# A change to a kernel

A Trainium2 kernel in raw Bass. Each change is traced through the code before it is run; then its result is given, and at the end why.

## The inputs

The reference program's inputs, by name, type and shape:

~~~text
x: float32 [2, 512, 128]
ctx_768: float32 [2, 154, 96]
mask_1x1xSxS2_bk0: bool [1, 1, 512, 154]
L0_xattn_ln_gamma: float32 [128]
L0_xattn_ln_beta: float32 [128]
L0_xattn_Wq: float32 [128, 1024]
L0_xattn_Wkv: float32 [96, 2048]
L0_xattn_Wo: float32 [1024, 128]
L0_xattn_bo: float32 [128]
L0_ffn_gate_w: float32 [8, 128]
L0_ffn_up_w: float32 [8, 128, 128]
L0_ffn_up_b: float32 [8, 128]
L0_ffn_down_w: float32 [8, 128, 128]
L0_ffn_down_b: float32 [8, 128]
L0_ffn_sh_up_w: float32 [128, 128]
L0_ffn_sh_up_b: float32 [128]
L0_ffn_sh_down_w: float32 [128, 128]
L0_ffn_sh_down_b: float32 [128]
L1_xattn_Wq: float32 [128, 512]
L1_xattn_Wk: float32 [96, 512]
L1_xattn_Wv: float32 [96, 512]
L1_xattn_Wo: float32 [512, 128]
L1_xattn_bo: float32 [128]
L1_ffn_Wq: float32 [128, 128]
L1_ffn_Wk: float32 [128, 128]
L1_ffn_Wv: float32 [128, 128]
L1_ffn_Wo: float32 [128, 128]
L1_ffn_g1: float32 [128]
L1_ffn_b1: float32 [128]
L1_ffn_g2: float32 [128]
L1_ffn_b2: float32 [128]
L1_ffn_Wg: float32 [128, 8]
L1_ffn_W1: float32 [8, 128, 64]
L1_ffn_W2: float32 [8, 64, 128]
~~~

## The kernel

This version passes the check below. Parts that the changes do not touch are left out, as marked.

~~~python
# ... lines 1 to 3 stand in the diff
F32 = mybir.dt.float32
BF16 = mybir.dt.bfloat16
U32 = mybir.dt.uint32
ALU = mybir.AluOpType
ACT = mybir.ActivationFunctionType
AX = mybir.AxisListType
P = 128
EPS = 1e-5
BLOCKED = -float(2.0 ** 100)
def build(nc, t, out, stop=4):
    B, S, D = t["x"].shape
    _, T, C = t["ctx_768"].shape
    QT = S // P
    R = T - P
    STRIP = 32
    G4 = 4
    DH = 64
    H0 = t["L0_xattn_Wq"].shape[1] // DH
    H1 = t["L1_xattn_Wq"].shape[1] // DH
    E = t["L0_ffn_up_w"].shape[0]
    HS, DS = 16, 8
    XSCALE = float(DH) ** -0.5
    SSCALE = float(DS) ** -0.5
    EH = t["L1_ffn_W1"].shape[2]
    CHUNKS = [(c, min(P, G4 * T - c), list(range(c // T, (min(c + P, G4 * T) - 1) // T + 1)))
              for c in range(0, G4 * T, P)]
    BLOCKS = [(k, h) for k, (_, _, hs) in enumerate(CHUNKS) for h in hs]
    FIRST = [BLOCKS.index((k, hs[0])) for k, (_, _, hs) in enumerate(CHUNKS)]
    assert (B, S, D, DH, QT) == (2, 512, 128, 64, 4) and R <= STRIP and HS * DS == D and 2 * EH == P
    ctx = ExitStack()
    with ctx:
        def sb(name, shape, dt=F32):
            return ctx.enter_context(nc.sbuf_tensor(name, shape, dt))
        def sem(name):
            return ctx.enter_context(nc.semaphore(name))
# ... lines 39 to 49 left out
        OT_ = sb("OT", [P, (H0 // 2 + 1) * S])
        xh = sb("xh", [P, B, QT, D])
        xT = sb("xT", [P, B, S])
        ident = sb("ident", [P, P])
        identb = sb("identb", [P, P], BF16)
        rows = sb("rows", [16, P])
# ... lines 56 to 61 stand in the diff
        rstd = sb("rstd", [P, B, QT])
        v2 = sb("v2", [P, B, QT])
        r2 = sb("r2", [P, B, QT])
        ctxm = m.take(B * C).rearrange("p (b c) -> p b c", b=B)
        ctxr = m.take(B * C).rearrange("p (b c) -> p b c", b=B)[0:STRIP]
        ctxT = m.take(B * G4 * T).rearrange("p (b r k) -> p b r k", b=B, r=G4)
        masku = m.take(QT * T // 4, mybir.dt.uint8).rearrange("p (q k) -> p q k", q=QT)
        maskb = m.take(QT * T // 2, BF16).rearrange("p (q k) -> p q k", q=QT)
        Wqk = m.take(2 * D).rearrange("p (i d) -> p i d", i=2)
        maskf = OT_[:, 0:QT * T].rearrange("p (q k) -> p q k", q=QT)
        allow = sb("allow", [P, QT, 4])
        own = sb("own", [P, len(BLOCKS)])
        class Layer:
            pass
        xa = []
# ... lines 77 to 103 left out
        mx = sb("mx", [P, 2, QT, G4])
        nm = sb("nm", [P, 2, QT, G4])
# ... lines 106 to 117 left out
        ex = sb("ex", [P, B, QT, E])
# ... lines 119 to 153 left out
        W = {k: sem(f"ld_{k}") for k in ("x", "ctx", "rows", "mask", "Wq0", "Wk0", "Wv0", "Wo0", "bo", "gate",
                                         "upw", "dnw", "Wq1", "Wk1", "Wv1", "Wo1", "Wg", "Ws", "W1", "W2")}
        ident_ready = sem("ident_ready")
        consts = sem("consts")
# ... lines 158 to 160 left out
        nm_ready = sem("nm_ready")
# ... lines 162 to 166 left out
        mask_ready = sem("mask_ready")
        mp_ready = sem("mp_ready")
        lg_ready = sem("lg_ready")
        ex_ready = sem("ex_ready")
# ... lines 171 to 184 left out
        units = [[(b, g) for b in range(B) for g in range(H // G4)] for H in (H0, H1, HS)]
# ... lines 186 to 188 left out
        before = [0, len(units[0]), len(units[0]) + len(units[1])]
        def filled(eng, key):
            ring, buf, turn = at[key]
            eng.wait_ge(FULL[ring][buf], turn + 1)
            return RING[ring][buf]
        def freed(key):
            ring, buf, _ = at[key]
            return FREE[ring][buf]
        def taken(eng, key):
            eng.wait_ge(freed(key), at[key][2] + 1)
# ... lines 199 to 203 left out
        def _(pe):
            mm = nc.tensor.matmul
            tr = nc.tensor.transpose
            def claim(ring, key):
                buf, turn = uses[ring] % 2, uses[ring] // 2
                uses[ring] += 1
                assert key not in at, key
                at[key] = (ring, buf, turn)
                if turn:
                    pe.wait_ge(FREE[ring][buf], turn)
                return RING[ring][buf]
            def full(key):
                return FULL[at[key][0]][at[key][1]]
            def xt(stage, b):
                pe.wait_ge(xh_ready, stage * B + b + 1)
                ps = claim("C", ("xT", stage, b))
                for q in range(QT):
                    last = tr(ps[:, q * P:(q + 1) * P], xh[:, b, q, :], ident[:, :])
                last.then_inc(full(("xT", stage, b)), 1)
# ... lines 223 to 237 left out
            def weightsT(a):
                n = a.n
                pe.wait_ge(W[f"Wq{n}"], 16)
                for c0 in range(0, a.H // 2, 4):
# ... lines 242 to 244 left out
                    last.then_inc(full(("wqT", n, c0)), 1)
            def keysT(a):
                n = a.n
                pe.wait_ge(W[f"Wk{n}"], 16)
                pe.wait_ge(ctx_ready, 1)
                pe.wait_ge(ctx_pads, n + 1)
                for c in range(a.H // 2):
                    ps = claim("C", ("kT", n, c))
                    mm(ps[:, 0:B * T].rearrange("p (b k) -> p b k", b=B), a.Wk[:, c * P:(c + 1) * P],
                       ctxT[:, :, 0, :], start=True, stop=True).then_inc(full(("kT", n, c)), 1)
            def keys(a, h):
                n, c = a.n, h // 2
                taken(pe, ("wqT", n, c // 4 * 4))
                taken(pe, ("kT", n, c))
                if n == 0 and h == 0:
                    pe.wait_ge(kt_pads, 1)
# ... lines 261 to 301 stand in the diff
                        ps = claim("TTCTC"[k], ("pt", n, u, k))
                        for q in range(QT):
                            last = tr(ps[0:size, q * P:(q + 1) * P], Pq[:, q, c0:c0 + size], ident[:, :])
                        last.then_inc(full(("pt", n, u, k)), 1)
                def values(u, q):
                    b, g = uu[u]
                    if q == 0:
                        if n == 0 and u == 0:
                            pe.wait_ge(consts, 2)
# ... lines 311 to 320 left out
                    last.then_inc(full(("pv", n, u, q)), 1)
                def outT(u):
                    taken(pe, ("pv", n, u, QT - 1))
                    for c in range(2):
# ... lines 325 to 327 left out
                        last.then_inc(full(("oT", n, u, c)), 1)
                def project(u):
                    b, g = uu[u]
                    pe.wait_ge(W[f"Wo{n}"], 16)
                    taken(pe, ("oT", n, u, 1))
                    ps = claim("C", ("proj", n, b))
                    for q in range(QT):
                        for c in range(a.H // 2):
# ... lines 336 to 358 stand in the diff
                    weightsT(xa[1])
                    keysT(xa[1])
                outT(len(uu) - 1)
# ... lines 362 to 365 left out
            def ffn(n):
                for b in range(B):
                    xt(1 + 3 * n, b)
                    taken(pe, ("xT", 1 + 3 * n, b))
                    if n == 0:
                        taken(pe, "gateT")
                        pe.wait_ge(W["upw"], 32)
                    else:
                        pe.wait_ge(W["Wg"], 16)
                        pe.wait_ge(W["W1"], 16)
# ... lines 376 to 379 left out
                    last.then_inc(full(("gate", n, b)), 1)
                    ups = E + 1 if n == 0 else E // 2
                    for e in range(ups):
                        ps = claim("T", ("up", n, b, e))
# ... lines 384 to 390 stand in the diff
                    ps = claim("C", ("cT", n, b))
                    for q in range(QT):
                        last = tr(ps[0:3 * E, q * 64:(q + 1) * 64].bitcast(BF16),
                                  cparts[:, b, q, :, :].rearrange("p a e -> p (a e)"), identb[:, :])
                    last.then_inc(full(("cT", n, b)), 1)
                    if n == 0:
# ... lines 397 to 399 left out
                        last.then_inc(full(("combT", b)), 1)
                        if b == 0:
                            pe.wait_ge(consts, 3)
                def weights(b, e):
# ... lines 404 to 411 left out
                    last.then_inc(full(("cb", n, b, e)), 1)
                def downs(b, q):
# ... lines 414 to 430 left out
                    if q == QT - 1:
                        last.then_inc(full(("dn", n, b)), 1)
# ... lines 433 to 440 left out
                for q in range(QT):
                    downs(0, q)
# ... lines 443 to 448 stand in the diff
                pe.wait_ge(wqk_ready, 4)
                xt(3, b)
                taken(pe, ("xT", 3, b))
                for i in range(2):
                    ps = claim("C", ("qk", b, i))
                    mm(ps[:, :], Wqk[:, i, :], xT[:, b, :],
                       start=True, stop=True).then_inc(full(("qk", b, i)), 1)
# ... lines 456 to 459 left out
                last.then_inc(full(("vs", b)), 1)
            def self_attention():
# ... lines 462 to 484 left out
                def maxima(u):
                    pe.wait_ge(mp_ready, u + 1)
                    ps = claim("T", ("smT", u))
                    for q in range(QT):
                        last = tr(ps[0:8, q * 64:(q + 1) * 64].bitcast(BF16),
                                  mparts[:, u % 2, q, :, :].rearrange("p a h -> p (a h)"), identb[:, :])
                    last.then_inc(full(("smT", u)), 1)
# ... lines 492 to 516 left out
                for u in range(len(uu)):
# ... lines 518 to 521 left out
                    for kt in range(QT):
                        for j in range(G4):
                            h = G4 * g + j
                            ps = claim("T", ("sst", u, kt, j))
                            mm(ps[:, :], stackk[b][:, h, kt * P:(kt + 1) * P], stackq[b][:, h // 2, :],
                               start=True, stop=True).then_inc(full(("sst", u, kt, j)), 1)
# ... lines 528 to 545 left out
                row_project(B - 1)
            context()
            weightsT(xa[0])
# ... lines 549 to 555 stand in the diff
            cross(xa[1], ahead=AHEAD)
            self_attention()
            ffn(1)
        @block.scalar
        def _(act):
            A = nc.scalar
            cp = A.copy
            def xt(stage, b):
                ps = filled(act, ("xT", stage, b))
                if stage in (0, 3, 4):
                    c = {0: 0, 3: 2, 4: 4}[stage]
                    if (stage, b) == (0, 0):
                        taken(act, "cols")
                    A.activation(xT[:, b, :], ps[:, :], ACT.Identity, bias=cols[:, c + 1:c + 2],
                                 scale=cols[:, c:c + 1]).then_inc(freed(("xT", stage, b)), 1)
                else:
                    cp(xT[:, b, :], ps[:, :]).then_inc(freed(("xT", stage, b)), 1)
            def keysT(a):
                for c in range(0, a.H // 2, 2):
                    ps = filled(act, ("kT", a.n, c))
                    for i in range(2):
                        r = slice(DH * i, DH * (i + 1))
                        last = cp(a.KT[r, 2 * c + i, :, :].rearrange("p b k -> p (b k)"), ps[r, 0:B * T])
                    last.then_inc(freed(("kT", a.n, c)), 1)
            def keys(a, h):
# ... lines 581 to 599 stand in the diff
                act.wait_ge(vpads_ready, b + 1)
                cp(VS[b][:, :, :, 0:DS], ps[:, :].rearrange("p (q h d) -> p q h d", q=QT, h=HS))\
                    .then_inc(freed(("vs", b)), 1)
            def cross(a, ahead=None):
                n, uu = a.n, units[a.n]
                def outT(u):
                    b, g = uu[u]
                    for c in range(2):
                        ps = filled(act, ("oT", n, u, c))
                        cp(OT[:, 2 * g + c, :], ps[:, :]).then_inc(freed(("oT", n, u, c)), 1)
                def exponentials(u, q0, q1):
                    if u == len(uu):
                        return
                    if uu[u][1] == 0 and q0 == 0:
                        xt(2 * n, uu[u][0])
                    for q in range(q0, q1):
                        ps = filled(act, ("s", n, u, q))
                        act.wait_ge(nm_ready, QT * (n * len(units[0]) + u) + q + 1)
                        for j in range(G4):
                            c = 512 * (j // 2) + T * (j % 2)
# ... lines 620 to 626 stand in the diff
                        ps = filled(act, ("pt", n, u, k))
                        cp(PT[0:size, k, :], ps[0:size, :]).then_inc(freed(("pt", n, u, k)), 1)
                    exponentials(u + 1, 0, 2)
# ... lines 630 to 637 left out
                if n == 0:
                    for h in (0, 2):
                        keys(xa[1], h)
# ... lines 641 to 648 stand in the diff
                            A.activation(hidden(b)[:, e, :], ps[:, :], ACT.Silu, bias=cols[:, 6 + e:7 + e])\
                                .then_inc(freed(("up", n, b, e)), 1)
                        else:
# ... lines 652 to 658 stand in the diff
                    if n == 0:
                        ps = filled(act, ("combT", b))
                        cp(combT[:, b, :], ps[0:E, :]).then_inc(freed(("combT", b)), 1)
# ... lines 662 to 664 left out
            def self_attention():
                uu, G = units[2], HS // G4
                def maxima(u):
                    ps = filled(act, ("smT", u))
                    if u >= 2:
                        act.wait_ge(mrow_ready, 16 * 4 * (u - 1))
                    cp(mT[:, u % 2, :], ps[0:8, 0:256].bitcast(BF16)).then_inc(freed(("smT", u)), 1)
                def back(u):
                    ps = filled(act, ("spv", u))
                    cp(OS[:, u % 2, :], ps[:, :]).then_inc(freed(("spv", u)), 1)
                def row_outT(b):
                    ps = filled(act, ("onT", b))
                    cp(OT[:, b, :], ps[:, :]).then_inc(freed(("onT", b)), 1)
                maxima(0)
                self_in(1)
                for u in range(len(uu)):
# ... lines 681 to 683 left out
                    for kt in range(QT):
# ... lines 685 to 689 left out
                        for j in range(G4):
                            ps = filled(act, ("sst", u, kt, j))
                            A.activation(PT[:, 4 * kt + j, :], ps[:, :], ACT.Exp, scale=SSCALE)\
                                .then_inc(freed(("sst", u, kt, j)), 1)
# ... lines 694 to 699 left out
            act.dma_start(ctxm[:, :, :], t["ctx_768"][:, 0:P, :].rearrange("b k c -> k b c")).then_inc(W["ctx"], 16)
            act.dma_start(ctxr[0:R, :, :], t["ctx_768"][:, P:T, :].rearrange("b k c -> k b c")).then_inc(W["ctx"], 16)
            act.dma_start(xa[0].Wk[0:C, :], t["L0_xattn_Wkv"][:, 0:H0 * DH]).then_inc(W["Wk0"], 16)
            act.dma_start(xa[0].Wv[0:C, :], t["L0_xattn_Wkv"][:, H0 * DH:2 * H0 * DH]).then_inc(W["Wv0"], 16)
            ps = filled(act, "ctxT")
            rows_ = ps[0:C, 0:B * T].rearrange("c (b k) -> c b k", b=B)
            cp(ctxT[0:C, :, 0, :], rows_).then_inc(ctx_ready, 1)
            cp(ctxT[0:C, :, 1:G4, :], rows_.unsqueeze(2).broadcast_to([C, B, G4 - 1, T])).then_inc(freed("ctxT"), 1)
# ... lines 708 to 714 stand in the diff
            cp(gateT[:, :], ps[:, 0:E]).then_inc(freed("gateT"), 1)
            cross(xa[0])
            ffn(0)
# ... lines 718 to 721 left out
        def _(dve):
            V = nc.vector
            tt = V.tensor_tensor
            def seq(ins):
                link(dve, "dve", ins)
            def statistics(stage, b):
                src = y if stage == 4 else x
                if stage == 0:
                    dve.wait_ge(W["x"], 16 * (b + 1))
                for q in range(QT):
                    ins = V.bn_stats(stats[:, b, q, :], src[:, b, q, :])
                seq(ins)
                for q in range(QT):
                    ins = V.bn_aggr(mv[:, b, q, :], stats[:, b, q, :])
                ins.then_inc(stats_ready, 1)
            def normalise(stage, b):
                src = y if stage == 4 else x
                dve.wait_ge(rstd_ready, B * stage + b + 1)
                r = r2 if stage == 0 else rstd
                for q in range(QT):
                    dst = y if stage == 3 else xh
                    ins = V.tensor_scalar(dst[:, b, q, :], src[:, b, q, :], mv[:, b, q, 0:1], r[:, b, q:q + 1],
                                          ALU.subtract, ALU.mult)
                if stage == 3:
                    seq(ins)
                    ins = tt(xh[:, b, :, :], y[:, b, :, :],
                             r2[:, b, :].unsqueeze(2).broadcast_to([P, QT, D]), ALU.mult)
                ins.then_inc(xh_ready, 1)
            def norm(stage, b):
                statistics(stage, b)
                normalise(stage, b)
            def weightsT(a):
                for c0 in range(0, a.H // 2, 4):
                    ps = filled(dve, ("wqT", a.n, c0))
                    V.tensor_copy(a.WqT[:, c0:c0 + 4, :].rearrange("p c k -> p (c k)"), ps[:, :])\
                        .then_inc(freed(("wqT", a.n, c0)), 1)
            def keysT(a):
                for c in range(1, a.H // 2, 2):
                    ps = filled(dve, ("kT", a.n, c))
                    for i in range(2):
                        r = slice(DH * i, DH * (i + 1))
                        ins = V.tensor_copy(a.KT[r, 2 * c + i, :, :].rearrange("p b k -> p (b k)"), ps[r, 0:B * T])
                    ins.then_inc(freed(("kT", a.n, c)), 1)
            def keys(a, h):
# ... lines 766 to 782 stand in the diff
                seq(V.tensor_copy(hi, m))
                seq(tt(r, m, hi, ALU.subtract))
                V.tensor_copy(lo, r).then_inc(mp_ready, 1)
            def self_in(b):
                for i in range(2):
# ... lines 788 to 791 left out
                    V.tensor_copy(p1, ps[:, :]).then_inc(part_ready, 1)
                    dve.wait_ge(part_ready, 3 * (2 * b + i) + 1)
                    tt(qkr[:, i, :], ps[:, :], p1, ALU.subtract).then_inc(freed(("qk", b, i)), 1)
                    taken(dve, ("qk", b, i))
# ... lines 796 to 813 stand in the diff
                    z = rz[:, u % 2, q, :]
                    seq(V.reciprocal(z, v[:, :, DH]))
                    if n == 0:
                        seq(tt(z, z, allow[:, q, 2:3].broadcast_to([P, G4]), ALU.add))
                    tt(Ou[:, u % 2, q, :].rearrange("p (h d) -> p h d", h=G4), v[:, :, 0:DH],
                       z.unsqueeze(2).broadcast_to([P, G4, DH]), ALU.mult).then_inc(freed(("pv", n, u, q)), 1)
                def project(b):
                    dve.wait_ge(xb_ready, B * 2 * n + b + 1)
                    ps = filled(dve, ("proj", n, b))
                    row = x[:, b, :, :].rearrange("p q d -> p (q d)")
# ... lines 824 to 845 stand in the diff
                        normalise(2 * n + 1, uu[u - 1][0])
                if n == 0:
                    weightsT(xa[1])
# ... lines 849 to 853 left out
            def gate(n, b):
                l, e_, m, z = lg[:, b, :, :], ex[:, b, :, :], g1[:, b, :, 0:1], g1[:, b, :, 1:2]
                wide = [P, QT, E]
                ps = filled(dve, ("gate", n, b))
                V.tensor_copy(l.rearrange("p q e -> p (q e)"), ps[:, 0:QT * E]).then_inc(freed(("gate", n, b)), 1)
                taken(dve, ("gate", n, b))
                seq(V.tensor_reduce(g1[:, b, :, 0], l, AX.X, ALU.max))
                tt(e_, l, m.broadcast_to(wide), ALU.subtract).then_inc(lg_ready, 1)
                dve.wait_ge(ex_ready, B * n + b + 1)
                if n == 0:
                    seq(V.tensor_reduce(g1[:, b, :, 1], e_, AX.X, ALU.add))
                    seq(V.reciprocal(g1[:, b, :, 1], g1[:, b, :, 1]))
                    seq(tt(e_, e_, z.broadcast_to(wide), ALU.mult))
                    ranked = ex
                else:
                    ranked = lg
                for q in range(QT):
                    seq(V.max(top[:, b, q, :], ranked[:, b, q, :]))
                    seq(V.max_index(topi[:, b, q, :], top[:, b, q, :], ranked[:, b, q, :]))
                seq(V.tensor_copy(topf[:, b, :, :], topi[:, b, :, :]))
                if n == 0 and b == 0:
                    dve.wait_ge(consts, 3)
                for k in range(2):
                    ins = tt(oh[:, b, :, k, :], iota[:, :].unsqueeze(1).broadcast_to(wide),
                             topf[:, b, :, k:k + 1].broadcast_to(wide), ALU.is_equal)
                    seq(ins)
                seq(tt(oh[:, b, :, 0, :], oh[:, b, :, 0, :], oh[:, b, :, 1, :], ALU.add))
                c = comb[:, b, :, :]
                seq(tt(c, e_, oh[:, b, :, 0, :], ALU.mult))
                seq(V.tensor_reduce(g1[:, b, :, 2], c, AX.X, ALU.add))
                if n == 0:
                    seq(V.tensor_scalar(g1[:, b, :, 2], g1[:, b, :, 2], 1e-20, None, ALU.add))
                seq(V.reciprocal(g1[:, b, :, 3], g1[:, b, :, 2]))
                ins = tt(c, c, g1[:, b, :, 3:4].broadcast_to(wide), ALU.mult)
                seq(ins)
                p1, p2, p3 = (cparts[:, b, :, k, :] for k in range(3))
                r = cr[:, b, :, :]
                seq(V.tensor_copy(p1, c))
                seq(tt(r, c, p1, ALU.subtract))
                seq(V.tensor_copy(p2, r))
                tt(p3, r, p2, ALU.subtract).then_inc(cparts_ready, 1)
            def ffn(n):
# ... lines 896 to 898 left out
                for b in range(B):
                    for e in range(spread):
# ... lines 901 to 905 left out
                        tt(h, h, ps[:, :], ALU.mult).then_inc(freed(("cb", n, b, e)), 1)
                        if n == 0 and b == 0 and e % 4 == 3:
                            keys(xa[1], 5 + 2 * (e // 4))
                for b in range(B):
                    dve.wait_ge(xb_ready, B * (1 + 2 * n) + b + 1)
                    ps = filled(dve, ("dn", n, b))
                    row = x[:, b, :, :].rearrange("p q d -> p (q d)")
# ... lines 913 to 919 stand in the diff
                def maxima(count):
                    for _ in range(count):
                        u, k = next(pairs, (None, None))
                        if u is None:
                            return
                        ps = filled(dve, ("ss", u, k))
                        j = 2 * (k % 2)
                        V.tensor_reduce(mx[:, u % 2, k // 2, j:j + 2], ps[:, :].rearrange("p (i k) -> p i k", i=2),
                                        AX.X, ALU.max).then_inc(freed(("ss", u, k)), 1)
                        if k == 7:
                            taken(dve, ("ss", u, 7))
                            parts(u)
                def back(u):
# ... lines 933 to 937 left out
                    tt(On[:, :, G4 * g:G4 * (g + 1), :], v[:, :, :, 0:DS],
                       z.unsqueeze(3).broadcast_to([P, QT, G4, DS]), ALU.mult).then_inc(freed(("sO", u)), 1)
                def row_project(b):
                    ps = filled(dve, ("sproj", b))
                    row = y[:, b, :, :].rearrange("p q d -> p (q d)")
                    tt(row, ps[:, :], row, ALU.add).then_inc(freed(("sproj", b)), 1)
# ... lines 944 to 947 left out
                for u in range(len(uu)):
# ... lines 949 to 955 left out
                    maxima(3)
                back(len(uu) - 1)
                row_project(B - 1)
# ... lines 959 to 979 stand in the diff
            self_attention()
            ffn(1)
        @block.gpsimd
        def _(pool):
            G = nc.gpsimd
            def seq(ins):
                link(pool, "pool", ins)
# ... lines 987 to 993 left out
            seq(G.memset(ctxT[C:P, :, :, :], 0.0))
            seq(G.memset(xa[0].Wk[C:P, :], 0.0))
# ... lines 996 to 1001 stand in the diff
                for base, sign in ((c0 - T * h, 1), (T * (h + 1) - 1 - c0, -1)):
                    seq(G.affine_select(out=own[:, i:i + 1], in_=own[:, i:i + 1], compare_op=ALU.is_ge, fill=0.0,
                                        base=base, pattern=[[0, 1]], channel_multiplier=sign))
            G.memset(v2[:, :, :], 0.0).then_inc(consts, 1)
            pool.wait_ge(consts, 1)
# ... lines 1007 to 1009 left out
            ones(xa[0]).then_inc(consts, 1)
            pool.wait_ge(consts, 2)
            def norm(stage, b):
                pool.wait_ge(stats_ready, B * stage + b + 1)
                half = mhalf[:, 0:QT]
                twice = stage in (0, 3)
                seq(G.tensor_scalar(ve[:, b, :], mv[:, b, :, 1], EPS, None, ALU.add))
                ins = G.tensor_tensor(rstd[:, b, :], ve[:, b, :], half, ALU.pow)
                if twice:
                    seq(ins)
                    seq(G.tensor_tensor(v2[:, b, :], mv[:, b, :, 1], rstd[:, b, :], ALU.mult))
                    seq(G.tensor_tensor(v2[:, b, :], v2[:, b, :], rstd[:, b, :], ALU.mult))
                    seq(G.tensor_scalar(v2[:, b, :], v2[:, b, :], EPS, None, ALU.add))
                    ins = G.tensor_tensor(r2[:, b, :], v2[:, b, :], half, ALU.pow)
                    if stage == 0:
# ... lines 1025 to 1030 stand in the diff
                    pool.wait_ge(W["bo"], 48)
                o = x[:, b, :, :]
                G.tensor_tensor(o, o, bo[:, stage, :].unsqueeze(1).broadcast_to([P, QT, D]), ALU.add)\
                    .then_inc(xb_ready, 1)
            def expert_selections():
# ... lines 1036 to 1042 left out
                G.tensor_copy(iota[:, :], iotai[:, :]).then_inc(consts, 1)
                pool.wait_ge(consts, 3)
# ... lines 1045 to 1050 left out
            G.memset(xa[1].KT[0:DH, 1:H1:2, :, :], 0.0).then_inc(ctx_pads, 1)
# ... lines 1052 to 1056 left out
            pool.wait_ge(W["Ws"], 64)
            for i in range(2):
                for par in range(2):
                    G.tensor_copy(Wqk[:, i, 64 * par:64 * (par + 1)].rearrange("p (d c) -> p c d", d=DS),
# ... lines 1061 to 1070 stand in the diff
                for par in range(2):
                    r = slice(32 + 64 * par, 64 + 64 * par)
                    seq(G.memset(stackk[b][r, par:HS:2, :], -1.0))
# ... lines 1074 to 1083 left out
            seq(G.memset(VS[1][:, :, :, DS:STRIP], 0.0))
            G.memset(VS[1][:, :, :, DS:DS + 1], 1.0).then_inc(vpads_ready, 1)
            for b in range(B):
# ... lines 1087 to 1101 stand in the diff
                load(rows[i:i + 1, :], row(t[k]), "rows")
            load(rows[6:14, :], t["L0_ffn_up_b"], "rows")
            load(rows[14:15, :], row(t["L0_ffn_sh_up_b"]), "rows")
            load(gwr[:, :], t["L0_ffn_gate_w"], "gate")
# ... lines 1106 to 1181 left out
~~~

## The check

Each version is built for the chip and then run in the instruction-level simulator with its race detector on. The run must end, and the outputs must be finite and agree with the reference within bounds. A version can fail by a data race, a semaphore race, a deadlock, NaN or inf, wrong values, a read of memory that it has not written, or a refusal by the build. The simulator fills memory that was never written with NaN and refuses most reads of bytes that still belong to an earlier tile.

## Change 1, to the kernel above

~~~diff
--- before.py
+++ after.py
@@ -1,3 +1,4 @@
+import math
 from contextlib import ExitStack
 import concourse.bass as bass
 from concourse import mybir
@@ -56,6 +57,7 @@
         cols = sb("cols", [P, 16])
         bo = sb("bo", [P, 3, D])
         mhalf = sb("mhalf", [P, 16])
+        euler = sb("euler", [P, QT * E])
         stats = sb("stats", [P, B, QT, 6])
         mv = sb("mv", [P, B, QT, 2])
         ve = sb("ve", [P, B, QT])
@@ -261,41 +263,43 @@
                 ps = claim("T", ("kp", n, h))
                 mm(ps[:, 0:B * T], a.WqT[:, c, :], a.KT[:, h, :, :].rearrange("p b k -> p (b k)"),
                    start=True, stop=True).then_inc(full(("kp", n, h)), 1)
-            def context_values(a):
+            def context_values(a, b, ks):
                 n = a.n
-                pe.wait_ge(W[f"Wv{n}"], 16)
-                taken(pe, "ctxT")
+                if b == 0 and ks[0] == 0:
+                    pe.wait_ge(W[f"Wv{n}"], 16)
+                    taken(pe, "ctxT")
                 wv = a.Wv[:, :].rearrange("c (g j d) -> c g j d", j=G4, d=DH)
-                for b in range(B):
-                    for k, (c0, size, hs) in enumerate(CHUNKS):
-                        ps = claim("S", ("v", n, b, k))
-                        o = ps[0:size, 0:a.G * len(hs) * DH].rearrange("p (g j d) -> p g j d", g=a.G, d=DH)
-                        mm(o, ctxT[:, b, :, :].rearrange("c r k -> c (r k)")[:, c0:c0 + size],
-                           wv[:, :, hs[0]:hs[-1] + 1, :], start=True, stop=True).then_inc(full(("v", n, b, k)), 1)
+                for k in ks:
+                    c0, size, hs = CHUNKS[k]
+                    ps = claim("C", ("v", n, b, k))
+                    o = ps[0:size, 0:a.G * len(hs) * DH].rearrange("p (g j d) -> p g j d", g=a.G, d=DH)
+                    mm(o, ctxT[:, b, :, :].rearrange("c r k -> c (r k)")[:, c0:c0 + size],
+                       wv[:, :, hs[0]:hs[-1] + 1, :], start=True, stop=True).then_inc(full(("v", n, b, k)), 1)
+            def scores(a, u, q):
+                n, uu = a.n, units[a.n]
+                if u == len(uu):
+                    return
+                b, g = uu[u]
+                if q == 0:
+                    if n == 0 and u == 0:
+                        pe.wait_ge(mask_ready, 1)
+                    if g == 0:
+                        xt(2 * n, b)
+                        taken(pe, ("xT", 2 * n, b))
+                    taken(pe, ("kp", n, G4 * g + 2))
+                    taken(pe, ("kp", n, G4 * g + 3))
+                ps = claim("S", ("s", n, u, q))
+                for i in range(2):
+                    last = mm(ps[:, 512 * i:512 * i + 2 * T], xT[:, b, q * P:(q + 1) * P],
+                              a.KP[:, b, G4 * g + 2 * i:G4 * g + 2 * i + 2, :].rearrange("p h k -> p (h k)"),
+                              start=True, stop=(n == 1))
+                    if n == 0:
+                        last = mm(ps[:, 512 * i:512 * i + 2 * T].rearrange("p (j k) -> p j k", j=2),
+                                  identb[:, :], maskb[:, q, :].unsqueeze(1).broadcast_to([P, 2, T]),
+                                  start=False, stop=True)
+                last.then_inc(full(("s", n, u, q)), 1)
             def cross(a, ahead=None):
                 n, uu = a.n, units[a.n]
-                def scores(u, q):
-                    if u == len(uu):
-                        return
-                    b, g = uu[u]
-                    if q == 0:
-                        if n == 0 and u == 0:
-                            pe.wait_ge(mask_ready, 1)
-                        if g == 0:
-                            xt(2 * n, b)
-                            taken(pe, ("xT", 2 * n, b))
-                        taken(pe, ("kp", n, G4 * g + 2))
-                        taken(pe, ("kp", n, G4 * g + 3))
-                    ps = claim("S", ("s", n, u, q))
-                    for i in range(2):
-                        last = mm(ps[:, 512 * i:512 * i + 2 * T], xT[:, b, q * P:(q + 1) * P],
-                                  a.KP[:, b, G4 * g + 2 * i:G4 * g + 2 * i + 2, :].rearrange("p h k -> p (h k)"),
-                                  start=True, stop=(n == 1))
-                        if n == 0:
-                            last = mm(ps[:, 512 * i:512 * i + 2 * T].rearrange("p (j k) -> p j k", j=2),
-                                      identb[:, :], maskb[:, q, :].unsqueeze(1).broadcast_to([P, 2, T]),
-                                      start=False, stop=True)
-                    last.then_inc(full(("s", n, u, q)), 1)
                 def turn(u):
                     taken(pe, ("s", n, u, QT - 1))
                     for k, (c0, size, hs) in enumerate(CHUNKS):
@@ -336,23 +340,32 @@
                             last = mm(ps[:, q * D:(q + 1) * D], OT[:, c, q * P:(q + 1) * P], a.Wo[:, c, :],
                                       start=(c == 0), stop=(c == a.H // 2 - 1))
                     last.then_inc(full(("proj", n, b)), 1)
-                for q in range(QT):
-                    scores(0, q)
+                if n == 0:
+                    scores(a, 0, 0)
+                scores(a, 0, 1)
+                if n == 0:
+                    context_values(a, 0, (0, 1, 2, 3, 4))
+                scores(a, 0, 2)
+                if n == 0:
+                    context_values(a, 1, (0, 1))
+                scores(a, 0, 3)
+                if n == 0:
+                    context_values(a, 1, (2, 3, 4))
                 for u in range(len(uu)):
                     row_end = u and uu[u - 1][1] == a.G - 1
                     turn(u)
-                    scores(u + 1, 0)
-                    scores(u + 1, 1)
+                    scores(a, u + 1, 0)
+                    scores(a, u + 1, 1)
                     if u:
                         outT(u - 1)
                     if ahead == u:
                         self_in(0)
                     values(u, 0)
-                    scores(u + 1, 2)
+                    scores(a, u + 1, 2)
                     if row_end:
                         project(u - 1)
                     values(u, 1)
-                    scores(u + 1, 3)
+                    scores(a, u + 1, 3)
                     values(u, 2)
                     values(u, 3)
                 if n == 0:
@@ -384,7 +397,8 @@
                         w = upw[:, e, :] if n == 0 else W1[:, 2 * e:2 * e + 2, :].rearrange("p e h -> p (e h)")
                         mm(ps[:, :], w, xT[:, b, :], start=True, stop=True).then_inc(full(("up", n, b, e)), 1)
                 if n == 0:
-                    context_values(xa[1])
+                    for b in range(B):
+                        context_values(xa[1], b, (0, 1, 2, 3, 4))
                 spread = E if n == 0 else E // 2
                 def rows_(b):
                     pe.wait_ge(cparts_ready, B * n + b + 1)
@@ -443,6 +457,8 @@
                     for e in range(2 + q * (spread - 2) // QT, 2 + (q + 1) * (spread - 2) // QT):
                         weights(1, e)
                 for q in range(QT):
+                    if n == 0 and q == 2:
+                        scores(xa[1], 0, 0)
                     downs(1, q)
             def self_in(b):
                 pe.wait_ge(W["Ws"], 64)
@@ -549,7 +565,6 @@
             keysT(xa[0])
             for h in range(H0):
                 keys(xa[0], h)
-            context_values(xa[0])
             columns()
             cross(xa[0])
             ffn(0)
@@ -581,19 +596,16 @@
                 ps = filled(act, ("kp", a.n, h))
                 cp(a.KP[:, :, h, :], ps[:, 0:B * T].rearrange("p (b k) -> p b k", b=B))\
                     .then_inc(freed(("kp", a.n, h)), 1)
-            def context_values(a):
+            def context_values(a, b, ks):
                 n = a.n
-                if n == 0:
-                    act.wait_ge(consts, 1)
-                for b in range(B):
-                    for k in range(0, len(CHUNKS), 2 if n == 0 else 1):
-                        c0, size, hs = CHUNKS[k]
-                        ps = filled(act, ("v", n, b, k))
-                        v = ps[0:size, 0:a.G * len(hs) * DH].rearrange("p (g j d) -> p g j d", g=a.G, d=DH)
-                        for j in range(len(hs)):
-                            last = A.activation(a.VB[0:size, b, :, FIRST[k] + j, 0:DH], v[:, :, j, :], ACT.Copy,
-                                                scale=own[0:size, FIRST[k] + j:FIRST[k] + j + 1])
-                        last.then_inc(freed(("v", n, b, k)), 1)
+                for k in ks:
+                    c0, size, hs = CHUNKS[k]
+                    ps = filled(act, ("v", n, b, k))
+                    v = ps[0:size, 0:a.G * len(hs) * DH].rearrange("p (g j d) -> p g j d", g=a.G, d=DH)
+                    for j in range(len(hs)):
+                        last = A.activation(a.VB[0:size, b, :, FIRST[k] + j, 0:DH], v[:, :, j, :], ACT.Copy,
+                                            scale=own[0:size, FIRST[k] + j:FIRST[k] + j + 1])
+                    last.then_inc(freed(("v", n, b, k)), 1)
             def self_in(b):
                 xt(3, b)
                 ps = filled(act, ("vs", b))
@@ -620,7 +632,16 @@
                             last = A.activation(Pq[:, q, j * T:(j + 1) * T], ps[:, c:c + T], ACT.Exp,
                                                 bias=nm[:, u % 2, q, j:j + 1], scale=XSCALE)
                         last.then_inc(freed(("s", n, u, q)), 1)
-                exponentials(0, 0, QT)
+                exponentials(0, 0, 2)
+                if n == 0:
+                    act.wait_ge(consts, 1)
+                    context_values(a, 0, (0, 2, 4))
+                exponentials(0, 2, 3)
+                if n == 0:
+                    context_values(a, 1, (0,))
+                exponentials(0, 3, 4)
+                if n == 0:
+                    context_values(a, 1, (2, 4))
                 for u in range(len(uu)):
                     for k in range(0, len(CHUNKS), 2):
                         size = CHUNKS[k][1]
@@ -641,8 +662,6 @@
             def ffn(n):
                 for b in range(B):
                     xt(1 + 3 * n, b)
-                    act.wait_ge(lg_ready, B * n + b + 1)
-                    A.activation(ex[:, b, :, :], ex[:, b, :, :], ACT.Exp).then_inc(ex_ready, 1)
                     for e in range(E + 1 if n == 0 else E // 2):
                         ps = filled(act, ("up", n, b, e))
                         if n == 0:
@@ -652,7 +671,8 @@
                             A.activation(hidden(b)[:, e, :], ps[:, :], ACT.Relu)\
                                 .then_inc(freed(("up", n, b, e)), 1)
                 if n == 0:
-                    context_values(xa[1])
+                    for b in range(B):
+                        context_values(xa[1], b, (0, 1, 2, 3, 4))
                 for b in range(B):
                     ps = filled(act, ("cT", n, b))
                     cp(cT[:, b, :], ps[0:3 * E, 0:256].bitcast(BF16)).then_inc(freed(("cT", n, b)), 1)
@@ -708,7 +728,6 @@
             keysT(xa[0])
             for h in range(0, H0, 2):
                 keys(xa[0], h)
-            context_values(xa[0])
             ps = filled(act, "cols")
             cp(cols[:, 0:15], ps[:, 0:15]).then_inc(freed("cols"), 1)
             ps = filled(act, "gateT")
@@ -766,17 +785,15 @@
                 ps = filled(dve, ("kp", a.n, h))
                 V.tensor_copy(a.KP[:, :, h, :], ps[:, 0:B * T].rearrange("p (b k) -> p b k", b=B))\
                     .then_inc(freed(("kp", a.n, h)), 1)
-            def context_values(a):
-                dve.wait_ge(consts, 1)
-                for b in range(B):
-                    for k in range(1, len(CHUNKS), 2):
-                        c0, size, hs = CHUNKS[k]
-                        ps = filled(dve, ("v", a.n, b, k))
-                        v = ps[0:size, 0:a.G * len(hs) * DH].rearrange("p (g j d) -> p g j d", g=a.G, d=DH)
-                        for j in range(len(hs)):
-                            ins = V.tensor_scalar(a.VB[0:size, b, :, FIRST[k] + j, 0:DH], v[:, :, j, :],
-                                                  own[0:size, FIRST[k] + j:FIRST[k] + j + 1], None, ALU.mult)
-                        ins.then_inc(freed(("v", a.n, b, k)), 1)
+            def context_values(a, b, ks):
+                for k in ks:
+                    c0, size, hs = CHUNKS[k]
+                    ps = filled(dve, ("v", a.n, b, k))
+                    v = ps[0:size, 0:a.G * len(hs) * DH].rearrange("p (g j d) -> p g j d", g=a.G, d=DH)
+                    for j in range(len(hs)):
+                        ins = V.tensor_scalar(a.VB[0:size, b, :, FIRST[k] + j, 0:DH], v[:, :, j, :],
+                                              own[0:size, FIRST[k] + j:FIRST[k] + j + 1], None, ALU.mult)
+                    ins.then_inc(freed(("v", a.n, b, k)), 1)
             def parts(u):
                 m, r = mx[:, u % 2, :, :], mr[:, u % 2, :, :]
                 hi, lo = (mparts[:, u % 2, :, a, :] for a in range(2))
@@ -796,18 +813,19 @@
                     V.tensor_copy(p2, qkr[:, i, :]).then_inc(part_ready, 1)
                     dve.wait_ge(part_ready, 3 * (2 * b + i) + 2)
                     tt(p3, qkr[:, i, :], p2, ALU.subtract).then_inc(part_ready, 1)
+            def maxima(a, u, q0, q1):
+                n, uu = a.n, units[a.n]
+                if u == len(uu):
+                    return
+                for q in range(q0, q1):
+                    ps = filled(dve, ("s", n, u, q))
+                    seq(V.tensor_reduce(mx[:, u % 2, q, :],
+                                        ps[:, :].rearrange("p (i k) -> p i k", i=2)[:, :, 0:2 * T].rearrange(
+                                            "p i (j k) -> p i j k", j=2), AX.X, ALU.max))
+                    V.tensor_scalar(nm[:, u % 2, q, :], mx[:, u % 2, q, :], -XSCALE, None, ALU.mult)\
+                        .then_inc(nm_ready, 1)
             def cross(a, ahead=None):
                 n, uu = a.n, units[a.n]
-                def maxima(u, q0, q1):
-                    if u == len(uu):
-                        return
-                    for q in range(q0, q1):
-                        ps = filled(dve, ("s", n, u, q))
-                        seq(V.tensor_reduce(mx[:, u % 2, q, :],
-                                            ps[:, :].rearrange("p (i k) -> p i k", i=2)[:, :, 0:2 * T].rearrange(
-                                                "p i (j k) -> p i j k", j=2), AX.X, ALU.max))
-                        V.tensor_scalar(nm[:, u % 2, q, :], mx[:, u % 2, q, :], -XSCALE, None, ALU.mult)\
-                            .then_inc(nm_ready, 1)
                 def outputs(u, q):
                     ps = filled(dve, ("pv", n, u, q))
                     v = ps[:, 0:G4 * (DH + 1)].rearrange("p (h d) -> p h d", h=G4)
@@ -824,22 +842,37 @@
                     tt(row, ps[:, :], row, ALU.add).then_inc(freed(("proj", n, b)), 1)
                     taken(dve, ("proj", n, b))
                     statistics(2 * n + 1, b)
-                maxima(0, 0, QT)
+                if n == 0:
+                    maxima(a, 0, 0, 2)
+                    dve.wait_ge(consts, 1)
+                    context_values(a, 0, (1, 3))
+                    maxima(a, 0, 2, 3)
+                    context_values(a, 1, (1,))
+                    maxima(a, 0, 3, 4)
+                    context_values(a, 1, (3,))
+                    normalise(0, 1)
+                    seq(V.tensor_copy(maskf[:, :, :], masku[:, :, :]))
+                    seq(V.tensor_reduce(allow[:, :, 0], maskf[:, :, :], AX.X, ALU.add))
+                    seq(V.reciprocal(allow[:, :, 1], allow[:, :, 0]))
+                    seq(V.tensor_scalar(allow[:, :, 2], allow[:, :, 1], 0.0, None, ALU.mult))
+                else:
+                    maxima(a, 0, 1, QT)
+                    normalise(2, 1)
                 for u in range(len(uu)):
                     row_end = u and uu[u - 1][1] == a.G - 1
                     for k in range(1, len(CHUNKS), 2):
                         size = CHUNKS[k][1]
                         ps = filled(dve, ("pt", n, u, k))
                         V.tensor_copy(PT[0:size, k, :], ps[0:size, :]).then_inc(freed(("pt", n, u, k)), 1)
-                    maxima(u + 1, 0, 2)
+                    maxima(a, u + 1, 0, 2)
                     if ahead == u:
                         self_in(0)
                     outputs(u, 0)
-                    maxima(u + 1, 2, 3)
+                    maxima(a, u + 1, 2, 3)
                     if row_end:
                         project(uu[u - 1][0])
                     outputs(u, 1)
-                    maxima(u + 1, 3, 4)
+                    maxima(a, u + 1, 3, 4)
                     outputs(u, 2)
                     outputs(u, 3)
                     if row_end:
@@ -913,7 +946,10 @@
                     tt(row, row, ps[:, 0:S], ALU.add).then_inc(freed(("dn", n, b)), 1)
                     if n == 0:
                         taken(dve, ("dn", n, b))
-                        norm(2, b)
+                        statistics(2, b)
+                        if b == 0:
+                            normalise(2, b)
+                            maxima(xa[1], 0, 0, 1)
             def self_attention():
                 uu, G = units[2], HS // G4
                 pairs = iter([(u, k) for u in range(len(uu)) for k in range(8)])
@@ -959,21 +995,16 @@
             V.memset(xa[0].KT[DH:P, 0:H0:2, :, :], 0.0)
             V.memset(xa[0].KT[0:DH, 1:H0:2, :, :], 0.0).then_inc(kt_pads, 1)
             weightsT(xa[0])
-            statistics(0, 0)
-            statistics(0, 1)
             keysT(xa[0])
             for h in range(1, H0, 2):
                 keys(xa[0], h)
-            normalise(0, 0)
+                if h in (1, 5):
+                    statistics(0, h // 4)
+                if h == 11:
+                    normalise(0, 0)
             dve.wait_ge(W["mask"], 16)
             V.tensor_scalar(maskb[:, :, :], masku[:, :, :], -BLOCKED, BLOCKED, ALU.mult, ALU.add)\
                 .then_inc(mask_ready, 1)
-            context_values(xa[0])
-            normalise(0, 1)
-            seq(V.tensor_copy(maskf[:, :, :], masku[:, :, :]))
-            seq(V.tensor_reduce(allow[:, :, 0], maskf[:, :, :], AX.X, ALU.add))
-            seq(V.reciprocal(allow[:, :, 1], allow[:, :, 0]))
-            seq(V.tensor_scalar(allow[:, :, 2], allow[:, :, 1], 0.0, None, ALU.mult))
             cross(xa[0])
             ffn(0)
             cross(xa[1], ahead=AHEAD)
@@ -996,6 +1027,7 @@
             G.memset(xa[0].Wv[C:P, :], 0.0).then_inc(ctx_pads, 1)
             pool.wait_ge(ctx_pads, 1)
             seq(G.memset(mhalf[:, :], -0.5))
+            seq(G.memset(euler[:, :], math.e))
             seq(G.memset(own[:, :], 1.0))
             for i, (k, h) in enumerate(BLOCKS):
                 c0 = CHUNKS[k][0]
@@ -1025,6 +1057,11 @@
                         seq(ins)
                         ins = G.tensor_tensor(r2[:, b, :], r2[:, b, :], rstd[:, b, :], ALU.mult)
                 ins.then_inc(rstd_ready, 1)
+            def gate(n, b):
+                pool.wait_ge(lg_ready, B * n + b + 1)
+                o = ex[:, b, :, :].rearrange("p q e -> p (q e)")
+                G.tensor_tensor(o, euler[:, :], o, ALU.pow).then_inc(ex_ready, 1)
+                pool.wait_ge(ex_ready, B * n + b + 1)
             def add_bias(stage, b):
                 pool.wait_ge(xh_ready, B * stage + b + 1)
                 if stage == 0 and b == 0:
@@ -1061,10 +1098,15 @@
                                   Ws[:, i, :].rearrange("p (c par d) -> p par c d", par=2, d=DS)[:, par, :, :])\
                         .then_inc(wqk_ready, 1)
                     pool.wait_ge(wqk_ready, 2 * i + par + 1)
-            for stage in (1, 2):
-                for b in range(B):
-                    norm(stage, b)
-                    add_bias(stage, b)
+            norm(1, 0)
+            add_bias(1, 0)
+            gate(0, 0)
+            norm(1, 1)
+            add_bias(1, 1)
+            gate(0, 1)
+            for b in range(B):
+                norm(2, b)
+                add_bias(2, b)
             pool.wait_ge(xb_ready, 3 * B)
             for b in range(B):
                 seq(G.memset(stackk[b][:, :, :], 0.0))
@@ -1087,15 +1129,16 @@
                 norm(4, b)
                 pool.wait_ge(xh_ready, B * 4 + b + 1)
                 G.tensor_tensor(x[:, b, :, :], x[:, b, :, :], y[:, b, :, :], ALU.add).then_inc(xb_ready, 1)
+                gate(1, b)
         @block.sync
         def _(sp):
             def load(dst, src, name):
                 sp.dma_start(dst, src).then_inc(W[name], 16)
             def row(v):
                 return v.rearrange("(a d) -> a d", a=1)
+            load(xa[0].Wq[:, :], t["L0_xattn_Wq"], "Wq0")
             for b in range(B):
                 load(x[:, b, :, :], t["x"][b].rearrange("(q p) d -> p q d", p=P), "x")
-            load(xa[0].Wq[:, :], t["L0_xattn_Wq"], "Wq0")
             load(masku[:, :, :], t["mask_1x1xSxS2_bk0"][0, 0].rearrange("(q p) k -> p q k", p=P), "mask")
             for i, k in enumerate(("L0_xattn_ln_gamma", "L0_xattn_ln_beta", "L1_ffn_g1", "L1_ffn_b1",
                                    "L1_ffn_g2", "L1_ffn_b2")):
~~~

### Trace

1. Inventory, in diff order.
- `import math`; new SBUF `euler` [128, QT*E].
- PE: `context_values(a, b, ks)` moves from ring "S" to "C". `scores` is lifted out of `cross`. Layer 0 mixes scores with values, and layer 1 issues `scores(xa[1], 0, 0)` inside `ffn(0)`.
- ACT: values are interleaved with `exponentials`, and the gate Exp is removed.
- DVE: `maxima` is lifted, `normalise(0, 1)` and the `maskf`/`allow` work move into `cross(0)`, and `normalise(2, 1)` moves into `cross(1)`. Statistics are interleaved with keys.
- Pool: `euler` memset; `gate(n, b)` waits `lg_ready` and increments `ex_ready`. The norm/add_bias loop is written out for stage 1, with `gate(0, 0)` and `gate(0, 1)` put in after each row's `add_bias`.
- SP: the Wq0 load goes first.

2. Does the "C" buffer hold the values? Its uses `ps[:, q * P:(q + 1) * P]`, q=0..3, need 512 columns. The product is `a.G * len(hs) * DH`. DVE's last `keys(xa[1], 5 + 2 * (e // 4))` gives h=7, so H1=8, G=2, and a two-head chunk takes 256. For layer 0, `h == 11` implies H0 at least 12: G=3 gives 384, G=4 gives 512. Both fit one 2 KiB bank.

3. Does the layer 0 start lock? PE issues s0, s1, then v00 to v04 on "C".
- v02 needs v00 freed. ACT frees it after exponentials 0 and 1, which need `nm_ready` 1 and 2 from DVE `maxima(a, 0, 0, 2)`; PE has issued those scores already.
- v03 needs v01, freed by DVE next. v04 needs v02 from ACT.
- s2 needs s0 freed, done by then. v10 needs v03 (DVE) and v11 needs v04 (ACT).
- DVE `maxima(a, 0, 2, 3)` needs s2, issued before v10. ACT frees v10 after exponential 2.
- s3 needs s1. v12 needs v10, v13 needs v11, and v14 needs v12, which ACT frees after exponential 3.
The order closes.

4. Is the moved `maskf` safe over `OT_`? ACT writes OT in `outT(0)`, after PE's oT transposes, which take ("pv", 0, 0, 3). DVE frees that in `outputs(0, 3)`, later on its own queue than the maskf reads. Later `allow` reads follow `seq`. Whether a DMA reuses the bytes of `masku` is in left-out lines.

5. Early layer 1 score. PE between `downs(1, 1)` and `downs(1, 2)` calls `xt(2, 0)`, waiting `xh_ready` 5. DVE gives it in `normalise(2, 0)` after dn(0), and needs `rstd_ready` 5 from Pool. ACT reaches `xt(2, 0)` in `cross(xa[1])`. The score does not need dn(1). DVE then runs `maxima(xa[1], 0, 0, 1)` before dn(1), and PE has issued that score before finishing dn(1). No cycle here, provided Pool reaches `norm(2, 0)`.

6. Exponential on Pool. `G.tensor_tensor(o, euler[:, :], o, ALU.pow)` reads SBUF only, and pow with tensor operands is already used in `norm`. e^(l-max) is finite. `euler` is written under `seq` before any gate. DVE waits `ex_ready` B*n+b+1, which Pool supplies in the order 1, 2, 3, 4.

7. Does Pool's new order meet DVE's? Pool runs `norm(1, 0)` (waits `stats_ready` 3, `rstd_ready` becomes 3), `add_bias(1, 0)` (waits `xh_ready` 3), `gate(0, 0)` (waits `lg_ready` 1), and only then `norm(1, 1)`, which raises `rstd_ready` to 4. The old loop ran `norm(1, 1)` with no such wait in front.
`lg_ready` 1 comes from `tt(e_, l, m.broadcast_to(wide), ALU.subtract).then_inc(lg_ready, 1)` in DVE `gate(0, 0)`. DVE must reach it without needing `rstd_ready` 4.

8. Where is DVE `normalise(1, 1)`? The printed loop call is `normalise(2 * n + 1, uu[u - 1][0])` under `row_end`, which covers only b=0 (uu[u-1] with g=G-1, u below len(uu)). Row 1 must come after the loop. The left-out places are five lines at the end of `cross` and three at the head of `ffn`.
The `ffn` body uses `spread`, which depends on n, and must call `gate` for both rows: the `spread` line, a loop over b and `gate(n, b)` already make three. The five lines must carry the odd `keysT`, keys 1 and 3, `project(B - 1)` and leave one for `normalise(2 * n + 1, B - 1)`. The exact text is left out, but this count leaves the normalise in `cross`, ahead of `gate(0, 0)`. `cross(1)` also needs its own row 1 stage 3 normalise before self-attention, which again places it there.

9. Following it: DVE at `dve.wait_ge(rstd_ready, B * stage + b + 1)` = 2*1+1+1 = 4. The value is 3: stage 0 gave 2 and `norm(1, 0)` one more. Pool, sole incrementer, waits at `lg_ready` 1 with value 0. DVE, sole source of that, is behind its wait. Could another engine raise either? ACT no longer touches the gate and PE only fills its PSUM. The Trainium skill's PSUM page calls the VectorE and GpSimdE queues strict FIFO, so neither engine passes its wait.

10. Same shape at stage 4. Pool: `norm(4, 0)`, `xh_ready` 9, the add, `gate(1, 0)` waiting `lg_ready` 3, then `norm(4, 1)` raising `rstd_ready` to 10. DVE's `gate(1, 0)` sits in `ffn(1)`, after `row_project(B - 1)`. That function's tail is left out. A norm of stage 4 there would need 10 first. The helper `norm(stage, b)` on DVE has lost its printed `ffn` caller, so its remaining use is probably there. This repeats the cycle, later.

11. Remaining places. DVE `normalise(2, 1)` follows `maxima(a, 0, 1, QT)`. Those scores need only xT row 0, dn frees and ACT frees, and Pool `norm(2, 1)` needs `stats_ready` 6, given at `statistics(2, 1)`. `add_bias(2, 0)` needs `xh_ready` 5. Both are in order. The SP swap changes only arrival, since W["x"] counts 16 and 32 on its own semaphore.

12. Weighing. Rings, the early score and the pow hold. The circular wait between Pool `gate(0, 0)` ahead of `norm(1, 1)` and DVE `normalise(1, 1)` ahead of `gate(0, 0)` would be met on every schedule. Its one soft point is that DVE's row 1 call stands in left-out lines, placed there by their count. The forecast is a hang near the end of the first cross-attention: DVE at `rstd_ready` 4, Pool at `lg_ready` 1.

Verdict before the run: it deadlocks (chance of passing: 23 in 100).

### Result

The version failed with a semaphore race.

~~~text
SemaphoreRace: DVE (I-3460) waits for semaphore $112 ld_x >= 16, which can be met by SP (I-4932) (incremented it to 16) and also by SP (I-4933) (incremented it to 32): on hardware the wait may pass after either.
~~~

## Trying a fix

The message concerns DVE's wait for `ld_x` >= 16. SP's I-4932 brings the count to 16 and I-4933 brings it to 32; these are the two `x` loads, one per row, on one semaphore. `statistics(0, 0)` waits for 16, and nothing orders the second load after that wait or after the first load's increments, so either can meet it. Before the change `Wq0` was loaded behind both rows, and DVE came to the statistics only after `weightsT`, whose PSUM fill needs PE's wait for `Wq0`. The order of the loads thus likely put both increments before DVE's wait. Moving `Wq0` to the front removed that. A repair has to count both loads or give each row its own semaphore. Waiting for 16 * B in stage 0 needs one line and keeps the `Wq0` load first. No other partial wait on `x` is printed.

~~~diff
--- before.py
+++ after.py
@@ -747,5 +747,5 @@
                 src = y if stage == 4 else x
                 if stage == 0:
-                    dve.wait_ge(W["x"], 16 * (b + 1))
+                    dve.wait_ge(W["x"], 16 * B)
                 for q in range(QT):
                     ins = V.bn_stats(stats[:, b, q, :], src[:, b, q, :])
~~~

Both loads are counted by each statistics wait, so no increment of `ld_x` is left over to meet it early, and neither load depends on DVE. The first race closes. The larger risk is the hidden cycle of steps 7 to 10: Pool's `gate(0, 0)` stands ahead of `norm(1, 1)`, while DVE likely needs `rstd_ready` 4 before its own gate. That makes a deadlock more likely than a pass. Chance of passing: 24 in 100.

The patched version deadlocked.

~~~text
DeadlockException: Deadlock detected!
simulate(): machine quiescent with 30 timeline(s) still parked — deadlock:
  core 0 I-1012: parked on SemWait { wait: SyncWait { sync_type: semaphore, id: 140, ant_name: Some("xh_ready"), wait_mode: sem_ge_imm, wait_value: Some(4), wait_reg: None }, receive_overhead_ns: 12 }
  core 0 I-2880: parked on SemWait { wait: SyncWait { sync_type: semaphore, id: 104, ant_name: Some("C0_full"), wait_mode: sem_ge_imm, wait_value: Some(40), wait_reg: None }, receive_overhead_ns: 8 }
  core 0 I-2882: parked on DeviceAcquire { device: Engine { engine: Activation, component: WAIT_STAGE }, role: OTHER, parts: DeviceParts { mask: 65535, mode: 0 } }
  core 0 I-2884: parked on DeviceAcquire { device: Engine { engine: Activation, component: WAIT_STAGE }, role: OTHER, parts: DeviceParts { mask: 65535, mode: 0 } }
[cut]
~~~

### A second try, on top of the first

The race on `ld_x` is gone; the deadlock it hid now shows, the one of steps 7 to 9. The shown part, cut after four waits, has I-1012 parked on `xh_ready` >= 4, the count that PE's `xt(1, 1)` needs, B + 1 + 1. DVE's `normalise(1, 1)` supplies it and needs `rstd_ready` 4. Pool stands at `gate(0, 0)` on `lg_ready` 1, ahead of `norm(1, 1)`, while DVE's gate likely comes after that normalise. I-2880, waiting for `C0_full` 40, likely follows from PE's stop. Pool has to run `norm(1, 1)` before `gate(0, 0)`; `add_bias(1, 1)` can stay between the gates, since row 1's normalise then no longer needs a gate. Step 10's loop has the same slip: `gate(1, 0)` precedes `norm(4, 1)`, so both stage 4 gates move behind both norms.

~~~diff
--- before.py
+++ after.py
@@ -1101,6 +1101,6 @@
             norm(1, 0)
             add_bias(1, 0)
+            norm(1, 1)
             gate(0, 0)
-            norm(1, 1)
             add_bias(1, 1)
             gate(0, 1)
@@ -1130,4 +1130,5 @@
                 pool.wait_ge(xh_ready, B * 4 + b + 1)
                 G.tensor_tensor(x[:, b, :, :], x[:, b, :, :], y[:, b, :, :], ALU.add).then_inc(xb_ready, 1)
+            for b in range(B):
                 gate(1, b)
         @block.sync
~~~

Pool now gives `rstd_ready` 4 and 10 before it waits for any `lg_ready` of that layer, so DVE can pass both row 1 normalises and reach its gates. `norm(1, 1)` needs only `stats_ready` 4, from the projection. The counts and their order on each semaphore stay the same. What remains is a race or a numerical fault later in the run that the hang hid, and DVE's order in the left-out lines. Chance of passing: 77 in 100.

The patched version passed the check.

The pass confirms the patches together: the full count of 32 cures the race, and Pool's new order cures the hang. The patched version was not run on a chip. Row 0's statistics now wait for row 1's load too; a semaphore per row would spare them that wait. The first try's "has to" was too strict: with the `Wq0` load put back behind both rows, as in the kernel before the change, the wait for 16 passed the check. That DVE's gate follows `normalise(1, 1)` was read into left-out lines, though the deadlock fits it. No run tested the stage 4 hunk alone.

## Why change 1 failed

The Trainium skill's DMA page gives the rule for the race: a DMA adds its 16 in single steps from engines that finish independently, so two in flight on one semaphore can reach 16 before the first has landed. A chip could therefore give `bn_stats` stale bytes of `x[:, 0]`. The same page says that an increment lands only after every earlier write from the same DMA engine. The old order therefore holds on a chip if the `Wq0` load runs on every engine that the `x` loads use, which is likely, though the declaration of `Wq` is left out.

The second fault has its own rule. An in-order queue must not wait for a result ahead of an instruction whose increment the producer of that result needs first.

The trace in hindsight. Step 11 went wrong: "The SP swap changes only arrival, since W["x"] counts 16 and 32 on its own semaphore." It assumed that a private semaphore makes each threshold belong to one DMA. Listing what had ordered the second load before the b=0 wait would have led to the `Wq0` load, which the last hunk of the change moves.

Step 3 left out that v00 and v01 also need their "C" buffers freed by earlier users, such as `("xT", 0, 0)`. No failure was shown there.

Steps 7 to 9 forecast a real hang that the race hid: the first try met it, and the patched version, with `norm(1, 1)` ahead of `gate(0, 0)`, ends. The count of left-out lines in step 8 placed DVE's normalise well. The stage 4 form of step 10 was mended in the same try, so no run shows whether it would have hung.

To carry over. When a change reorders DMA loads or moves a wait, check each wait for less than the full count of a semaphore shared by several DMAs, and name what orders the later DMAs' increments: before the wait, after it, or after the increments that it counts. The Trainium skill's DMA page says that neither the issuing queue nor a partial count shows that one given DMA has landed. When a change moves work into another engine's queue, trace every wait that now stands ahead of that engine's older increments.
